# A change to a kernel

A Trainium2 kernel in raw Bass. Each change is traced through the code before it is run; then its result is given, and at the end why.

## The inputs

From the reference program:

~~~python
kernel_name = 'mk_perceiver_d1_seqx_r8_d314b1'
~~~

The reference program's inputs, by name, type and shape:

~~~text
x: float32 [16, 32, 512]
ctx_4096: float32 [16, 512, 512]
L0_xattn_x1_scale: float32 [1]
L0_xattn_x1_zp: float32 [1]
L0_xattn_x2_scale: float32 [1]
L0_xattn_x2_zp: float32 [1]
L0_attn_wq: float32 [512, 512]
L0_attn_bq: float32 [512]
L0_attn_wk: float32 [512, 512]
L0_attn_bk: float32 [512]
L0_attn_wv: float32 [512, 512]
L0_attn_bv: float32 [512]
L0_attn_wl: float32 [512, 512]
L0_attn_bl: float32 [512]
L0_ffn_A_w: float32 [512, 512]
L0_ffn_B_w: float32 [512, 512]
L0_ffn_Wq_w: float32 [16, 512]
L0_ffn_keys: float32 [64, 16]
~~~

## The kernel

This version passes the check below. Parts that the changes do not touch are left out, as marked.

~~~python
from contextlib import ExitStack
import concourse.bass as bass
from concourse import mybir
ALU = mybir.AluOpType
ACT = mybir.ActivationFunctionType
AX_X = mybir.AxisListType.X
F32 = mybir.dt.float32
BF16 = mybir.dt.bfloat16
F16 = mybir.dt.float16
U8 = mybir.dt.uint8
U32 = mybir.dt.uint32
P = 128
Q = 32
LN_EPS = 1e-5
CENTER = 128.0
NEG = -3.0e38
TOP_K = 16
S = Q // 2
CUT = 26
E_SCALE = 16384.0
SCALING = 2.0
RAW_SLOTS = 4
U8_SLOTS = 4
BF_SLOTS = 4
def view(ap, offset, dims):
    return bass.AP(ap.tensor, ap.offset + offset, [ap.ap[0]] + dims)
def build(nc, x, ctx, quant_in, biases_in, wqT, wkT, wvT, aT, bT, wrT, keysT, out):
    NB, L, D = x.shape
    TILES = NB * L // P
    BPT = P // L
    KC = D // P
    E, RD = keysT.shape[1], keysT.shape[0]
    RANK = aT.shape[1] // E
    H = 32
    HD = D // H
    LW = L + 1
    assert L == Q and H == Q and HD == 16 and ctx.shape == (NB, D, D)
    with ExitStack() as stack:
        def sb(name, shape, dt=F32):
            return stack.enter_context(nc.sbuf_tensor(name, shape, dt))
        def ps(name, shape, dt=F32):
            return stack.enter_context(nc.psum_tensor(name, shape, dt))
        def sem(name):
            return stack.enter_context(nc.semaphore(name))
# ... lines 45 to 78 left out
        sem_ctx_bf = sem("ctx_bf")
# ... lines 80 to 101 left out
        sem_ctx_bf_pool = sem("ctx_bf_pool")
# ... lines 103 to 115 left out
        sem_oT_ready = sem("oT_ready")
        sem_o_recip = sem("o_recip")
        sem_o_scaled = sem("o_scaled")
        sem_x2_ready = sem("x2_ready")
        sem_ln3_stats = sem("ln3_stats")
        sem_ln3_mean = sem("ln3_mean")
        sem_ln3_eps = sem("ln3_eps")
        sem_ln3_rstd = sem("ln3_rstd")
        sem_ln3_shift = sem("ln3_shift")
        sem_h3_ready = sem("h3_ready")
        sem_h3_transposed = sem("h3_transposed")
        sem_h3T_ready = sem("h3T_ready")
        sem_router_q_done = sem("router_q_done")
        sem_router_q_ready = sem("router_q_ready")
# ... lines 130 to 140 left out
        sem_z_done = sem("z_done")
        sem_z_gated = sem("z_gated")
        sem_zg_transposed = sem("zg_transposed")
        sem_zgT_ready = sem("zgT_ready")
        sem_out_done = sem("out_done")
        sem_y_ready = sem("y_ready")
        ctx_in = [sem(f"ctx_in{i}") for i in range(RAW_SLOTS)]
        def words(t):
            return t[:, :].bitcast(U32)
        wq, wk, wv, wa, wb = (sb(n, [P, KC, D]) for n in ("wq", "wk", "wv", "wa", "wb"))
        wr = sb("wr", [P, KC, RD])
# ... lines 152 to 161 left out
        minus_half = sb("minus_half", [P, 1])
        x_sb = sb("x_sb", [P, TILES, D])
        h1_u8 = sb("h1_u8", [P, 2, D], U8)
        q1_rowsum = sb("q1_rowsum", [P, TILES])
# ... lines 166 to 178 left out
        h2T = sb("h2T", [P, KC, P])
        q_sb, k_sb, v_sb = (sb(n, [P, D]) for n in ("q_sb", "k_sb", "v_sb"))
        q_pack = sb("q_pack", [P, H * Q * 2], BF16)
        k_pack = sb("k_pack", [P, H * Q * 2], BF16)
        k_pack_lo = sb("k_pack_lo", [P, H * Q], BF16)
        v_pack = sb("v_pack", [P, D * 2], BF16)
        v_lo = sb("v_lo", [P, D], BF16)
        qT = sb("qT", [P, Q * H * 2], BF16)
        kT = sb("kT", [P, Q * H * 2], BF16)
# ... lines 188 to 194 left out
        eT = qT[:, :].bitcast(F16)
        oT = probs
        o_recip = sb("o_recip", [P, H])
        vT = words(k_sb)
        attn = k_sb
        h3 = sb("h3", [P, D])
        h3T = sb("h3T", [P, KC, P])
# ... lines 202 to 208 left out
        gate_sum = sb("gate_sum", [P, 1])
        gate_recip = sb("gate_recip", [P, 1])
        zg = sb("zg", [P, D])
        zgT = sb("zgT", [P, KC, P])
        q1 = v_pack[:, :].rearrange("p (s d) -> p s d", s=2)
        h1 = probs[:, :, :].rearrange("p (s a) h -> p s (a h)", s=2)
        ps1 = ps("ps1", [P, 2, 512])
        ps_att = ps("ps_att", [P, Q, H])
        ps_a = ps("ps_a", [P, D])
        ps_b = ps("ps_b", [P, D])
        ps_t0 = ps("ps_t0", [P, 512])
        ps_t1 = ps("ps_t1", [P, 512])
        ps_t = [ps_t0, ps_t1]
        PW = 2 * BPT * LW
        x_dram = x.rearrange("b l d -> (b l) d").rearrange("(t p) d -> p t d", p=P)
        out_dram = out.rearrange("b l d -> (b l) d").rearrange("(t p) d -> p t d", p=P)
        ctx_dram = ctx.rearrange("n (p c) d -> n p (c d)", c=KC)
        chunked = lambda w: w.rearrange("(c p) n -> p c n", p=P)
        def centred(n):
            tile, b = n // BPT, n % BPT
            if tile >= 2:
                return sem_ctx_bf_pool, n - BPT + 1
            return (sem_ctx_bf_pool, 2 * tile + b + 1) if b < 2 else (sem_ctx_bf, 2 * tile + b - 1)
        def product_bank(step, tile):
            return (ps_a, ps_b)[(5 * tile + step) % 2]
        block = stack.enter_context(nc.Block())
        @block.sync
        def _(sp):
            def load_ctx(n):
                if n >= RAW_SLOTS:
                    sp.wait_ge(sem_ctx_u8, n - RAW_SLOTS + 1)
                sp.dma_start(raw[:, n % RAW_SLOTS, :], ctx_dram[n]).then_inc(ctx_in[n % RAW_SLOTS], 16)
            sp.dma_start(x_sb[:, 0, :], x_dram[:, 0, :]).then_inc(sem_x_in, 16)
            for n in range(BPT):
                load_ctx(n)
            sp.dma_start(x_sb[:, 1:, :], x_dram[:, 1:, :]).then_inc(sem_x_rest_in, 16)
            sp.dma_start(wq[:, :, :], chunked(wqT)).then_inc(sem_wq_in, 16)
            sp.dma_start(biases[:, :, :], biases_in.partition_broadcast(P)).then_inc(sem_biases_in, 16)
            sp.dma_start(wk[:, :, :], chunked(wkT)).then_inc(sem_wk_in, 16)
            sp.dma_start(wv[:, :, :], chunked(wvT)).then_inc(sem_wv_in, 16)
            for n in range(BPT, BPT + 4):
                load_ctx(n)
            sp.dma_start(wr[:, :, :], chunked(wrT)).then_inc(sem_router_in, 16)
            sp.dma_start(keys[:, :], keysT).then_inc(sem_router_in, 16)
            sp.dma_start(wa[:, :, :], chunked(aT)).then_inc(sem_a_in, 16)
            sp.dma_start(wb[:, :, :], chunked(bT)).then_inc(sem_b_in, 16)
            for n in range(BPT + 4, NB):
                load_ctx(n)
            for t in range(TILES):
                sp.wait_ge(sem_y_ready, t + 1)
                sp.dma_start(out_dram[:, t, :], x_sb[:, t, :]).then_inc(sem_y_out, 16)
            sp.wait_ge(sem_y_out, 16 * TILES)
        @block.gpsimd
        def _(pool):
# ... lines 263 to 271 left out
            def rsqrt(norm, t, mean_sem, eps_sem, rstd_sem):
                pool.wait_ge(mean_sem, t + 1)
                nc.gpsimd.tensor_scalar(var_eps[:, norm, t:t + 1], mean_var[:, norm, t, 1:2], LN_EPS, None,
                                        ALU.add).then_inc(eps_sem, 1)
                pool.wait_ge(eps_sem, t + 1)
                nc.gpsimd.tensor_tensor(rstd[:, norm, t:t + 1], var_eps[:, norm, t:t + 1], minus_half[:, :],
                                        ALU.pow).then_inc(rstd_sem, 1)
            def center_ctx(n):
                if n >= NB:
                    return
                pool.wait_ge(sem_ctx_u8, n + 1)
                if n >= BF_SLOTS:
                    pool.wait_ge(sem_stage1_done, n - BF_SLOTS + 1)
                nc.gpsimd.tensor_scalar(cbf[:, n % BF_SLOTS, :, :], cu8[:, n % U8_SLOTS, :], -CENTER, 1.0,
                                        ALU.add, ALU.mult).then_inc(sem_ctx_bf_pool, 1)
            def take_hi(t, src, hi, hi_sem, rest_sem):
                pool.wait_ge(hi_sem, t + 1)
                nc.gpsimd.tensor_tensor(src, src, hi, ALU.subtract).then_inc(rest_sem, 1)
            def make_lo(t, rest, mid, lo, rest_sem, mid_sem, lo_sem):
                pool.wait_ge(rest_sem, t + 1)
                pool.wait_ge(mid_sem, t + 1)
                nc.gpsimd.tensor_tensor(lo, rest, mid, ALU.subtract).then_inc(lo_sem, 1)
            def finish_norm_3(t):
                rsqrt(2, t, sem_ln3_mean, sem_ln3_eps, sem_ln3_rstd)
                pool.wait_ge(sem_ln3_rstd, t + 1)
                nc.gpsimd.tensor_scalar(ln3_shift[:, t:t + 1], mean_var[:, 2, t, 0:1], rstd[:, 2, t:t + 1], -1.0,
                                        ALU.mult, ALU.mult).then_inc(sem_ln3_shift, 1)
            def residual_2(t):
                pool.wait_ge(sem_o_recip, t + 1)
                pool.wait_ge(sem_v_diag, 2 * BPT * (t + 1))
                nc.gpsimd.tensor_tensor(attn[:, :].rearrange("p (h d) -> p h d", d=HD), oT[:, :, 0:HD],
                                        view(o_recip[:, :], 0, [[1, H], [0, HD]]), ALU.mult).then_inc(sem_o_scaled, 1)
                pool.wait_ge(sem_o_scaled, t + 1)
                nc.gpsimd.tensor_tensor(x_sb[:, t, :], attn[:, :], x_sb[:, t, :], ALU.add).then_inc(sem_x2_ready, 1)
            heads = lambda ap: ap.rearrange("p (h d) -> p h d", d=HD)
            rsqrt(0, 0, sem_ln1_mean, sem_ln1_eps, sem_ln1_rstd)
            nc.gpsimd.memset(words(qdiag), 0).then_inc(sem_q_zeros, 1)
            center_ctx(0)
            center_ctx(1)
            rsqrt(1, 0, sem_ln2_mean, sem_ln2_eps, sem_ln2_rstd)
            for t in range(1, TILES):
                rsqrt(0, t, sem_ln1_mean, sem_ln1_eps, sem_ln1_rstd)
            half_heads = [[HD * H // 2, 2], [HD, H // 2], [1, HD]]
            for t in range(TILES + 1):
                if t < TILES:
                    take_hi(t, heads(q_sb[:, :]), view(q_pack[:, :], 0, [[2 * Q, H], [2, HD]]), sem_q_hi, sem_q_rest)
                if t >= 1:
                    finish_norm_3(t - 1)
                if t == TILES:
                    break
                make_lo(t, heads(q_sb[:, :]), view(q_pack[:, :], Q, [[2 * Q, H], [2, HD]]),
                        view(q_pack[:, :], 1, [[2 * Q, H], [2, HD]]), sem_q_rest, sem_q_mid, sem_q_lo)
                take_hi(t, heads(k_sb[:, :]), view(k_pack[:, :], 0, [[2 * Q, H], [2, HD]]), sem_k_hi, sem_k_rest)
                make_lo(t, view(k_sb[:, :], 0, half_heads), view(k_pack[:, :], 1, [[H * Q, 2], [2 * Q, H // 2], [2, HD]]),
                        view(k_pack_lo[:, :], 2 * HD, [[1, 2], [2 * Q, H // 2], [2, HD]]),
                        sem_k_rest, sem_k_mid, sem_k_lo)
                if t == 0:
                    center_ctx(BPT)
                take_hi(t, v_sb[:, :], view(v_pack[:, :], 0, [[2, D]]), sem_v_hi, sem_v_rest)
                make_lo(t, v_sb[:, :], view(v_pack[:, :], 1, [[2, D]]), v_lo[:, :], sem_v_rest, sem_v_mid, sem_v_lo)
                if t == 0:
                    center_ctx(BPT + 1)
                else:
                    center_ctx(BPT * (t + 1) + 3)
                center_ctx(BPT * (t + 2))
                if t + 1 < TILES:
                    rsqrt(1, t + 1, sem_ln2_mean, sem_ln2_eps, sem_ln2_rstd)
                center_ctx(BPT * (t + 2) + 1)
                center_ctx(BPT * (t + 2) + 2)
                residual_2(t)
        @block.scalar
        def _(act):
            def quantise_x(t):
                act.wait_ge(sem_ln1_done, t + 1)
                if t == 0:
                    act.wait_ge(sem_recip, 1)
                if t >= 2:
                    act.wait_ge(sem_q1_ready, t - 1)
                nc.scalar.activation(h1_u8[:, t % 2, :], h1[:, t % 2, :], ACT.Identity, bias=sc_in[:, 1:2],
                                     scale=sc_recip[:, 0:1]).then_inc(sem_x_u8, 1)
            def quantise_ctx(n):
                if n >= NB:
                    return
                act.wait_ge(ctx_in[n % RAW_SLOTS], 16 * (n // RAW_SLOTS + 1))
                if n >= U8_SLOTS:
                    act.wait_ge(*centred(n - U8_SLOTS))
                nc.scalar.activation(cu8[:, n % U8_SLOTS, :], raw[:, n % RAW_SLOTS, :], ACT.Identity,
                                     bias=sc_in[:, 3:4], scale=sc_recip[:, 2:3]).then_inc(sem_ctx_u8, 1)
            def copy_h2T(t):
                act.wait_ge(sem_h2_transposed, t + 1)
                if t >= 1:
                    act.wait_ge(sem_v_done, t)
                nc.scalar.copy(h2T[:, :, :], ps_t1[:, :]).then_inc(sem_h2T_ready, 1)
            def hi_q(t):
                act.wait_ge(sem_q_biased, t + 1)
                if t >= 1:
                    act.wait_ge(sem_qT_ready, t)
                nc.scalar.copy(view(q_pack[:, :], 0, [[2 * Q, H], [Q + 1, 2], [2, HD]]),
                               view(q_sb[:, :], 0, [[HD, H], [0, 2], [1, HD]])).then_inc(sem_q_hi, 1)
            def mid_q(t):
                act.wait_ge(sem_q_rest, t + 1)
                nc.scalar.copy(view(q_pack[:, :], Q, [[2 * Q, H], [2, HD]]),
                               view(q_sb[:, :], 0, [[HD, H], [1, HD]])).then_inc(sem_q_mid, 1)
            def hi_k(t):
                act.wait_ge(sem_k_biased, t + 1)
                if t >= 1:
                    act.wait_ge(sem_eT_ready, 2 * t)
                    act.wait_ge(sem_kT_ready, 2 * t)
                nc.scalar.copy(view(k_pack[:, :], 0, [[2 * Q, H], [Q, 2], [2, HD]]),
                               view(k_sb[:, :], 0, [[HD, H], [0, 2], [1, HD]])).then_inc(sem_k_hi, 1)
            def hi_k_again(t):
                act.wait_ge(sem_k_hi, t + 1)
                nc.scalar.copy(view(k_pack_lo[:, :], 0, [[1, 2], [2 * Q, H // 2], [2, HD]]),
                               view(k_pack[:, :], 0, [[H * Q, 2], [2 * Q, H // 2], [2, HD]])).then_inc(sem_k_hi_again, 1)
            def mid_k(t):
                act.wait_ge(sem_k_rest, t + 1)
                nc.scalar.copy(view(k_pack[:, :], 1, [[2 * Q, H], [Q, 2], [2, HD]]),
                               view(k_sb[:, :], 0, [[HD, H], [0, 2], [1, HD]])).then_inc(sem_k_mid, 1)
            def hi_v(t):
                act.wait_ge(sem_v_biased, t + 1)
                if t >= 1:
                    act.wait_ge(sem_v_diag, 2 * BPT * t)
                nc.scalar.copy(view(v_pack[:, :], 0, [[2, D]]), v_sb[:, :]).then_inc(sem_v_hi, 1)
            def mid_v(t):
                act.wait_ge(sem_v_rest, t + 1)
                nc.scalar.copy(view(v_pack[:, :], 1, [[2, D]]), v_sb[:, :]).then_inc(sem_v_mid, 1)
            def exp_scores(t, part):
                half = slice(S * part, S * (part + 1))
                act.wait_ge(sem_s_shifted, 2 * t + part + 1)
                nc.scalar.activation(probs[:, half, :], probs[:, half, :], ACT.Exp,
                                     scale=HD ** -0.5).then_inc(sem_s_exp, 1)
                act.wait_ge(sem_s_exp, 2 * t + part + 1)
                act.wait_ge(sem_kT_ready, 2 * (t + 1))
                nc.scalar.activation(e_pack.rearrange("p (i h w) -> p i h w", h=H, w=2)[:, half, :, 0],
                                     probs[:, half, :], ACT.Copy, scale=E_SCALE).then_inc(sem_e_hi, 1)
            def apply_norm_3(t):
                act.wait_ge(sem_ln3_shift, t + 1)
                if t >= 1:
                    act.wait_ge(sem_h3_transposed, t)
                nc.scalar.activation(h3[:, :], x_sb[:, t, :], ACT.Identity, bias=ln3_shift[:, t:t + 1],
                                     scale=rstd[:, 2, t:t + 1]).then_inc(sem_h3_ready, 1)
            def copy_h3T(t):
                act.wait_ge(sem_h3_transposed, t + 1)
                if t >= 1:
                    act.wait_ge(sem_z_done, t)
                nc.scalar.copy(h3T[:, :, :], ps_t1[:, :]).then_inc(sem_h3T_ready, 1)
            def copy_router_q(t):
                act.wait_ge(sem_router_q_done, t + 1)
                if t >= 1:
                    act.wait_ge(sem_router_done, t)
                nc.scalar.copy(router_qT[:, :], ps_t0[0:RD, 0:P]).then_inc(sem_router_q_ready, 1)
            def exp_gates(t):
                act.wait_ge(sem_r_masked, t + 1)
                act.wait_ge(sem_r_negmax, t + 1)
                if t >= 1:
                    act.wait_ge(sem_gate_ready, t)
                nc.scalar.activation(r_exp[:, :, :], r_scores[:, :, :], ACT.Exp,
                                     bias=r_negmax[:, 0:1]).then_inc(sem_r_exp, 1)
            def copy_zgT(t):
                act.wait_ge(sem_zg_transposed, t + 1)
                if t >= 1:
                    act.wait_ge(sem_out_done, t)
                nc.scalar.copy(zgT[:, :, :], ps_t1[:, :]).then_inc(sem_zgT_ready, 1)
# ... lines 435 to 442 left out
            for t in range(TILES + 1):
# ... lines 444 to 455 left out
                    hi_k_again(t)
                if t >= 1:
                    copy_h3T(t - 1)
                if t < TILES:
                    mid_k(t)
                    if t == 0:
                        quantise_ctx(BPT + 2)
                    hi_v(t)
                if t == 0:
                    quantise_ctx(BPT + 3)
                else:
                    copy_router_q(t - 1)
                if t < TILES:
                    mid_v(t)
                if t >= 1:
                    exp_gates(t - 1)
                if t < TILES:
                    exp_scores(t, 0)
                if t >= 1:
                    copy_zgT(t - 1)
                if t < TILES:
                    exp_scores(t, 1)
                    if t == 0:
                        quantise_ctx(BPT * (t + 2))
                    quantise_ctx(BPT * (t + 2) + 1)
                    quantise_ctx(BPT * (t + 2) + 2)
                if t + 1 < TILES:
                    copy_h2T(t + 1)
        @block.vector
        def _(dve):
            def norm_stats(src, norm, t, stats_sem, mean_sem):
                nc.vector.bn_stats(stats[:, norm, t, :], src).then_inc(stats_sem, 1)
                dve.wait_ge(stats_sem, t + 1)
                nc.vector.bn_aggr(mean_var[:, norm, t, :], stats[:, norm, t, :]).then_inc(mean_sem, 1)
            def norm_apply(dst, src, norm, t, rstd_sem, done_sem):
                dve.wait_ge(rstd_sem, t + 1)
                nc.vector.tensor_scalar(dst, src, mean_var[:, norm, t, 0:1], rstd[:, norm, t:t + 1],
                                        ALU.subtract, ALU.mult).then_inc(done_sem, 1)
            def scalars():
                dve.wait_ge(sem_scalars_in, 16)
                nc.vector.reciprocal(sc_recip[:, :], sc_in[:, :]).then_inc(sem_recip, 1)
                nc.vector.tensor_scalar(sc_off[:, :], sc_in[:, 1:4:2], -1.0, CENTER,
                                        ALU.mult, ALU.add).then_inc(sem_consts, 1)
                nc.vector.tensor_tensor(sc_prod[:, :], sc_in[:, 0:1], sc_in[:, 2:3], ALU.mult).then_inc(sem_consts, 1)
                dve.wait_ge(sem_consts, 2)
                nc.vector.tensor_tensor(sc_row[:, :], sc_off[:, 1:2], sc_prod[:, :], ALU.mult).then_inc(sem_consts, 1)
                nc.vector.tensor_scalar(sc_base[:, :], sc_off[:, 0:1], float(D), None,
                                        ALU.mult).then_inc(sem_consts, 1)
            def center_q1(t):
                dve.wait_ge(sem_x_u8, t + 1)
                if t >= 2:
                    dve.wait_ge(sem_q1_transposed, t - 1)
                nc.vector.tensor_scalar(q1[:, t % 2, :], h1_u8[:, t % 2, :], CENTER, None, ALU.subtract, ALU.add,
                                        accum_out=q1_rowsum[:, t:t + 1]).then_inc(sem_q1_ready, 1)
            def copy_q1T(t):
                dve.wait_ge(sem_q1_transposed, t + 1)
                if t == 0:
                    dve.wait_ge(sem_ones_q1, 1)
                src = ps_t[t % 2][:, 0:D // 2].bitcast(BF16).rearrange("p (c b l) -> p c b l", c=KC, l=L)
                nc.vector.tensor_copy(q1T[:, t, :, :, 0:L], src).then_inc(sem_q1T_ready, 1)
            def center_ctx(n):
                if n >= NB:
                    return
                dve.wait_ge(sem_ctx_u8, n + 1)
                if n >= BF_SLOTS:
                    dve.wait_ge(sem_stage1_done, n - BF_SLOTS + 1)
                nc.vector.tensor_scalar(cbf[:, n % BF_SLOTS, :, :], cu8[:, n % U8_SLOTS, :], CENTER, None,
                                        ALU.subtract).then_inc(sem_ctx_bf, 1)
            def finish_product(t):
                dve.wait_ge(sem_stage1_done, BPT * (t + 1))
                ones_col = view(ps1[:, 0, :], L, [[512, 2], [LW, 2 * BPT]])
                nc.vector.tensor_scalar(colsum[:, :].rearrange("p (k g) -> p k g", k=2), ones_col, sc_off[:, 0:1],
                                        None, ALU.mult).then_inc(sem_colsum_scaled, 1)
                dve.wait_ge(sem_colsum_scaled, t + 1)
                if t >= 1:
                    dve.wait_ge(sem_y1_transposed, t)
                for k in range(2):
                    G = 2 * BPT
                    nc.vector.tensor_tensor(
                        y1T[:, 2 * k:2 * k + 2, :].rearrange("p c n -> p (c n)").rearrange("p (g l) -> p g l", l=L),
                        view(ps1[:, k, :], 0, [[LW, G], [1, L]]),
                        view(colsum[:, :], G * k, [[1, G], [0, L]]), ALU.add).then_inc(sem_y1_ready, 1)
            def residual_1(t):
                dve.wait_ge(sem_y1_transposed, t + 1)
                dve.wait_ge(sem_x_shifted, t + 1)
                nc.vector.scalar_tensor_tensor(out=x_sb[:, t, :], in0=ps_t0[:, :], scalar=sc_prod[:, 0:1],
                                               in1=x_sb[:, t, :], op0=ALU.mult, op1=ALU.add).then_inc(sem_x1_ready, 1)
                dve.wait_ge(sem_x1_ready, t + 1)
                norm_stats(x_sb[:, t, :], 1, t, sem_ln2_stats, sem_ln2_mean)
            def norm_2(t):
                if t >= 1:
                    dve.wait_ge(sem_h2_transposed, t)
                norm_apply(h2[:, :], x_sb[:, t, :], 1, t, sem_ln2_rstd, sem_h2_ready)
            def bias_q(t):
                dve.wait_ge(sem_q_done, t + 1)
                if t == 0:
                    dve.wait_ge(sem_biases_in, 16)
                if t >= 1:
                    dve.wait_ge(sem_q_lo, t)
                nc.vector.tensor_tensor(q_sb[:, :], product_bank(0, t)[:, :], biases[:, 0, :], ALU.add).then_inc(sem_q_biased, 1)
            def bias_k(t):
                dve.wait_ge(sem_k_done, t + 1)
                if t >= 1:
                    dve.wait_ge(sem_x2_ready, t)
                nc.vector.tensor_tensor(k_sb[:, :], product_bank(1, t)[:, :], biases[:, 1, :], ALU.add).then_inc(sem_k_biased, 1)
            def bias_v(t):
                dve.wait_ge(sem_v_done, t + 1)
                if t >= 1:
                    dve.wait_ge(sem_v_lo, t)
                nc.vector.tensor_tensor(v_sb[:, :], product_bank(2, t)[:, :], biases[:, 2, :], ALU.add).then_inc(sem_v_biased, 1)
            def transpose_q(t):
                dve.wait_ge(sem_q_mid, t + 1)
                dve.wait_ge(sem_q_lo, t + 1)
                if t >= 1:
                    dve.wait_ge(sem_context_done, t)
                nc.vector.transpose(words(qT).rearrange("p (i h) -> p h i", h=H),
                                    words(q_pack).rearrange("p (h r) -> p h r", r=Q)).then_inc(sem_qT_ready, 1)
            def place_q(t, quadrants):
                dve.wait_ge(sem_qT_ready, t + 1)
                if t == 0:
                    dve.wait_ge(sem_q_zeros, 1)
                if t >= 1:
                    dve.wait_ge(sem_scores_done, 2 * t)
                for j in quadrants:
                    rows = slice(Q * j, Q * j + Q)
                    nc.vector.tensor_copy(
                        words(qdiag).rearrange("p (i m) -> p i m", m=P)[rows, :, Q * j:Q * j + Q],
                        words(qT).rearrange("p (i h) -> p i h", h=H)[rows]).then_inc(sem_q_diag, 1)
            def spread_k(t):
                dve.wait_ge(sem_k_mid, t + 1)
                dve.wait_ge(sem_k_lo, t + 1)
                dve.wait_ge(sem_k_hi_again, t + 1)
                if t >= 1:
                    dve.wait_ge(sem_scores_done, 2 * t)
                nc.vector.transpose(words(kT).rearrange("p (i h) -> p h i", h=H),
                                    words(k_pack).rearrange("p (h r) -> p h r", r=Q)).then_inc(sem_kT_ready, 1)
                nc.vector.transpose(words(kT_lo).rearrange("p (i h) -> p h i", h=H // 2),
                                    words(k_pack_lo).rearrange("p (h r) -> p h r", r=Q)).then_inc(sem_kT_ready, 1)
            def spread_v(t):
                dve.wait_ge(sem_v_mid, t + 1)
                dve.wait_ge(sem_k_lo, t + 1)
                nc.vector.transpose(vT.rearrange("p (i d) -> p d i", d=HD),
                                    words(v_pack).rearrange("p (h d) -> p d h", d=HD)).then_inc(sem_vT_ready, 1)
                dve.wait_ge(sem_vT_ready, t + 1)
                if t == 0:
                    dve.wait_ge(sem_v_ones, BPT)
                if t >= 1:
                    dve.wait_ge(sem_context_done, t)
                for j in range(BPT):
                    rows = slice(Q * j, Q * j + Q)
                    nc.vector.tensor_copy(
                        words(vdiag).rearrange("p (i m) -> p i m", m=P)[rows, :, Q * j:Q * j + HD],
                        vT.rearrange("p (i d) -> p i d", d=HD)[rows]).then_inc(sem_v_diag, 1)
            def spread_v_lo(t):
                dve.wait_ge(sem_v_lo, t + 1)
                for j in range(BPT):
                    rows = slice(Q * j, Q * j + Q)
                    nc.vector.transpose(
                        words(vdiag_lo).rearrange("p (i m) -> p m i", m=P // 2)[rows, Q * j // 2:(Q * j + HD) // 2, :],
                        words(v_lo).rearrange("p (h d) -> p d h", d=HD // 2)[rows]).then_inc(sem_v_diag, 1)
            def softmax_shift(t, part):
                half = slice(S * part, S * (part + 1))
                dve.wait_ge(sem_scores_done, 2 * t + part + 1)
                nc.vector.tensor_reduce(s_max[:, half], ps_att[:, half, :], AX_X, ALU.max).then_inc(sem_s_max, 1)
                dve.wait_ge(sem_s_max, 2 * t + part + 1)
                nc.vector.tensor_tensor(probs[:, half, :], ps_att[:, half, :],
                                        view(s_max[:, :], S * part, [[1, S], [0, H]]),
                                        ALU.subtract).then_inc(sem_s_shifted, 1)
            def transpose_probs(t, part):
                dve.wait_ge(sem_e_hi, 2 * t + part + 1)
                values = slice(S * H * part, S * H * (part + 1))
                halves = e_pack.rearrange("p (n w) -> p n w", w=2)
                nc.vector.scalar_tensor_tensor(out=halves[:, values, 1],
                                               in0=probs[:, :, :].rearrange("p i h -> p (i h)")[:, values],
                                               scalar=E_SCALE, in1=halves[:, values, 0], op0=ALU.mult,
                                               op1=ALU.subtract).then_inc(sem_e_lo, 1)
                dve.wait_ge(sem_e_lo, 2 * t + part + 1)
                dve.wait_ge(sem_q_diag, BPT * (t + 1))
                nc.vector.transpose(words(qT)[:, values], words(k_pack)[:, values]).then_inc(sem_eT_ready, 1)
            def transpose_context(t):
                dve.wait_ge(sem_context_done, t + 1)
                nc.vector.transpose(oT[:, :, :], view(ps_att[:, 0, :], 0, [[1, H], [H, Q]])).then_inc(sem_oT_ready, 1)
                dve.wait_ge(sem_oT_ready, t + 1)
                nc.vector.reciprocal(o_recip[:, :], oT[:, :, HD]).then_inc(sem_o_recip, 1)
            def norm_3(t):
                dve.wait_ge(sem_x2_ready, t + 1)
                norm_stats(x_sb[:, t, :], 2, t, sem_ln3_stats, sem_ln3_mean)
            def choose_experts(t):
                dve.wait_ge(sem_router_done, t + 1)
                if t >= 1:
                    dve.wait_ge(sem_r_exp, t)
                nc.vector.tensor_copy(r_scores[:, 0, :], ps_t0[:, 2 * P:2 * P + E]).then_inc(sem_r_copied, 1)
                dve.wait_ge(sem_r_copied, t + 1)
                nc.vector.max(r_top[:, 0, :], r_scores[:, 0, :]).then_inc(sem_r_top8, 1)
                dve.wait_ge(sem_r_top8, t + 1)
                nc.vector.match_replace(r_rest[:, :], r_top[:, 0, :], r_scores[:, 0, :], NEG).then_inc(sem_r_first8, 1)
                nc.vector.tensor_scalar(r_negmax[:, :], r_top[:, 0, 0:1], -1.0, None, ALU.mult).then_inc(sem_r_negmax, 1)
                dve.wait_ge(sem_r_first8, t + 1)
                nc.vector.max(r_top[:, 1, :], r_rest[:, :]).then_inc(sem_r_next8, 1)
                dve.wait_ge(sem_r_next8, t + 1)
                nc.vector.match_replace(r_scores[:, 1, :], r_top[:, 1, :], r_rest[:, :], NEG).then_inc(sem_r_masked, 1)
            def gates(t):
                dve.wait_ge(sem_r_exp, t + 1)
                nc.vector.tensor_tensor(gate[:, :], r_exp[:, 0, :], r_exp[:, 1, :], ALU.subtract)\
                    .then_inc(sem_gate_ready, 1)
                dve.wait_ge(sem_gate_ready, t + 1)
                nc.vector.tensor_reduce(gate_sum[:, :], gate[:, :], AX_X, ALU.add).then_inc(sem_gate_sum, 1)
                dve.wait_ge(sem_gate_sum, t + 1)
                nc.vector.reciprocal(gate_recip[:, :], gate_sum[:, :]).then_inc(sem_gate_recip, 1)
            def gate_z(t):
                dve.wait_ge(sem_z_done, t + 1)
                if t >= 1:
                    dve.wait_ge(sem_zg_transposed, t)
                nc.vector.scalar_tensor_tensor(
                    out=zg[:, :].rearrange("p (e r) -> p e r", e=E),
                    in0=product_bank(3, t + 1)[:, :].rearrange("p (e r) -> p e r", e=E), scalar=SCALING, in1=view(gate[:, :], 0, [[1, E], [0, RANK]]), op0=ALU.mult,
                    op1=ALU.mult).then_inc(sem_z_gated, 1)
            def residual_3(t):
                dve.wait_ge(sem_out_done, t + 1)
                dve.wait_ge(sem_gate_recip, t + 1)
                nc.vector.scalar_tensor_tensor(out=x_sb[:, t, :], in0=product_bank(4, t + 1)[:, :], scalar=gate_recip[:, 0:1],
                                               in1=x_sb[:, t, :], op0=ALU.mult, op1=ALU.add).then_inc(sem_y_ready, 1)
            def norm_1(t):
                if t >= 2:
                    dve.wait_ge(sem_x_u8, t - 1)
                norm_apply(h1[:, t % 2, :], x_sb[:, t, :], 0, t, sem_ln1_rstd, sem_ln1_done)
            def shift_x(t):
                dve.wait_ge(sem_q1_ready, t + 1)
                if t == 0:
                    dve.wait_ge(sem_consts, 4)
                nc.vector.tensor_scalar(row_term[:, t:t + 1], q1_rowsum[:, t:t + 1], sc_base[:, 0:1], sc_row[:, 0:1],
                                        ALU.add, ALU.mult).then_inc(sem_row_scale, 1)
                dve.wait_ge(sem_row_scale, t + 1)
                nc.vector.tensor_scalar(x_sb[:, t, :], x_sb[:, t, :], row_term[:, t:t + 1], None,
                                        ALU.add).then_inc(sem_x_shifted, 1)
            scalars()
            dve.wait_ge(sem_x_in, 16)
            norm_stats(x_sb[:, 0, :], 0, 0, sem_ln1_stats, sem_ln1_mean)
            norm_1(0)
            center_q1(0)
            shift_x(0)
            copy_q1T(0)
            nc.vector.memset(words(vdiag), 0).then_inc(sem_v_zeros, 1)
            nc.vector.memset(words(vdiag_lo), 0).then_inc(sem_v_zeros, 1)
            dve.wait_ge(sem_v_zeros, 2)
            for j in range(BPT):
                nc.vector.memset(view(vdiag[Q * j:Q * j + Q, :], 2 * (Q * j + HD), [[2 * P, Q]]), 1.0)\
                    .then_inc(sem_v_ones, 1)
            center_ctx(2)
            center_ctx(3)
            finish_product(0)
            residual_1(0)
            norm_2(0)
            dve.wait_ge(sem_x_rest_in, 16)
            for t in range(1, TILES):
                norm_stats(x_sb[:, t, :], 0, t, sem_ln1_stats, sem_ln1_mean)
            norm_1(1)
            norm_1(2)
            center_q1(1)
            norm_1(3)
            center_q1(2)
            for t in range(TILES + 1):
                if t < TILES:
                    bias_q(t)
                if t >= 1:
                    norm_3(t - 1)
                if t < TILES:
                    if t == 0:
                        copy_q1T(1)
                        copy_q1T(2)
                        center_q1(3)
                    bias_k(t)
                    if t == 0:
                        copy_q1T(3)
                        for u in range(1, TILES):
                            shift_x(u)
                    transpose_q(t)
                    place_q(t, (0, 1))
                    bias_v(t)
                    place_q(t, (2, 3))
                    spread_k(t)
                if t >= 1:
                    choose_experts(t - 1)
                    gates(t - 1)
                    gate_z(t - 1)
                else:
                    center_ctx(BPT + 2)
                if t < TILES:
                    softmax_shift(t, 0)
                    spread_v(t)
                    softmax_shift(t, 1)
                if t == 0:
                    center_ctx(BPT + 3)
                if t + 1 < TILES:
                    finish_product(t + 1)
                if t < TILES:
                    spread_v_lo(t)
                    transpose_probs(t, 0)
                if t + 1 < TILES:
                    residual_1(t + 1)
                if t < TILES:
                    transpose_probs(t, 1)
                if t + 1 < TILES:
                    norm_2(t + 1)
                if t >= 1:
                    residual_3(t - 1)
                if t < TILES:
                    transpose_context(t)
        @block.tensor
        def _(pe):
            def transpose_q1(t):
                pe.wait_ge(sem_q1_ready, t + 1)
                if t == 0:
                    pe.wait_ge(sem_identity_bf, 1)
                if t == 1:
                    pe.wait_ge(sem_h2T_ready, 1)
                if t == 2:
                    pe.wait_ge(sem_x1_ready, 1)
                if t == 3:
                    pe.wait_ge(sem_q1T_ready, 2)
                dst = ps_t[t % 2][:, 0:D // 2].bitcast(BF16)
                for c in range(KC):
                    last = nc.tensor.transpose(dst[:, c * P:(c + 1) * P], q1[:, t % 2, c::KC], ident_bf[:, :])
                last.then_inc(sem_q1_transposed, 1)
            def product(t):
                pe.wait_ge(sem_q1T_ready, t + 1)
                if t >= 1:
                    pe.wait_ge(sem_y1_ready, 2 * t)
                for b in range(BPT):
                    n = BPT * t + b
                    pe.wait_ge(*centred(n))
                    for m in range(KC):
                        col = (m % 2) * BPT * LW + b * LW
                        for c in range(KC):
                            last = nc.tensor.matmul(ps1[:, m // 2, col:col + LW],
                                                    cbf[:, n % BF_SLOTS, c, m * P:(m + 1) * P],
                                                    q1T[:, t, c, b, :], start=(c == 0), stop=(c == KC - 1))
                    last.then_inc(sem_stage1_done, 1)
            def transpose_y1(t):
                pe.wait_ge(sem_y1_ready, 2 * (t + 1))
                if t == 0:
                    pe.wait_ge(sem_identity, 1)
                    pe.wait_ge(sem_q1T_ready, 1)
                if t == 1:
                    pe.wait_ge(sem_q1T_ready, TILES)
                if t >= 2:
                    pe.wait_ge(sem_r_copied, t - 1)
                for c in range(KC):
                    last = nc.tensor.transpose(ps_t0[:, c * P:(c + 1) * P], y1T[:, c, :], ident[:, :])
                last.then_inc(sem_y1_transposed, 1)
            def transpose_rows(src, ready, done, t):
                pe.wait_ge(ready, t + 1)
                for c in range(KC):
                    last = nc.tensor.transpose(ps_t1[:, c * P:(c + 1) * P], src[:, c * P:(c + 1) * P], ident[:, :])
                last.then_inc(done, 1)
            def project(dst, aT, w, done, chunks=range(KC)):
                for c in chunks:
                    last = nc.tensor.matmul(dst[:, :], aT[:, c, :], w[:, c, :], start=(c == 0), stop=(c == KC - 1))
                if c == KC - 1:
                    last.then_inc(done, 1)
            def qkv(t):
# ... lines 817 to 819 left out
                if t >= 2:
                    pe.wait_ge(sem_z_gated, t - 1)
                project(product_bank(0, t), h2T, wq, sem_q_done)
                if t == 0:
# ... lines 824 to 839 left out
            def router_q(t):
                pe.wait_ge(sem_h3T_ready, t + 1)
                if t == 0:
                    pe.wait_ge(sem_router_in, 32)
                pe.wait_ge(sem_x1_ready, min(t + 2, TILES))
                if t >= 1:
                    pe.wait_ge(sem_r_copied, t)
                for c in range(KC):
                    last = nc.tensor.matmul(ps_t0[0:RD, 0:P], wr[:, c, :], h3T[:, c, :], start=(c == 0),
                                            stop=(c == KC - 1))
                last.then_inc(sem_router_q_done, 1)
            def router_scores(t):
                pe.wait_ge(sem_router_q_ready, t + 1)
                nc.tensor.matmul(ps_t0[:, 2 * P:2 * P + E], router_qT[:, :], keys[:, :], start=True,
                                 stop=True).then_inc(sem_router_done, 1)
            def scores(t):
                pe.wait_ge(sem_q_diag, BPT * (t + 1))
                pe.wait_ge(sem_kT_ready, 2 * (t + 1))
                if t >= 1:
                    pe.wait_ge(sem_oT_ready, t)
                for i in range(Q):
                    q_hm = view(qdiag[:, :], 2 * P * i, [[2, P]])
                    q_lh = view(qdiag[:, :], 2 * P * i + 1, [[2, P]])
                    nc.tensor.matmul(ps_att[:, i, :], q_hm, view(kT[:, :], 2 * H * i, [[2, H]]), start=True, stop=False)
                    nc.tensor.matmul(ps_att[:, i, :], q_hm, view(kT[:, :], 2 * H * i + 1, [[2, H]]), start=False,
                                     stop=False)
                    last = nc.tensor.matmul(ps_att[:, i, :].rearrange("p (w h) -> p w h", w=2), q_lh,
                                            view(kT_lo[:, :], H * i, [[1, 2], [2, H // 2]]), start=False, stop=True)
                    if (i + 1) % S == 0:
                        last.then_inc(sem_scores_done, 1)
            def context(t, first, end):
                if first == 0:
                    pe.wait_ge(sem_v_diag, 2 * BPT * (t + 1))
                e_halves = eT.rearrange("p (i h w) -> p i h w", h=H, w=2)
                for i in range(first, end):
                    if i % S == 0:
                        pe.wait_ge(sem_eT_ready, 2 * t + i // S + 1)
                    e_hi, e_lo = e_halves[:, i, :, 0], e_halves[:, i, :, 1]
                    v_hi = view(vdiag[:, :], 2 * P * i, [[2, P]])
                    v_mid = view(vdiag[:, :], 2 * P * i + 1, [[2, P]])
                    nc.tensor.matmul(ps_att[:, i, :], v_hi, e_hi, start=True, stop=False)
                    nc.tensor.matmul(ps_att[:, i, :], v_hi, e_lo, start=False, stop=False)
                    nc.tensor.matmul(ps_att[:, i, :], v_mid, e_hi, start=False, stop=False)
                    nc.tensor.matmul(ps_att[:, i, :], v_mid, e_lo, start=False, stop=False)
                    last = nc.tensor.matmul(ps_att[:, i, :], vdiag_lo[:, P * i:P * (i + 1)], e_hi, start=False,
                                            stop=True)
                if end == Q:
                    last.then_inc(sem_context_done, 1)
            def bottleneck(t):
                router_q(t)
                if t == 0:
                    pe.wait_ge(sem_a_in, 16)
                if t + 1 < TILES:
                    pe.wait_ge(sem_k_biased, t + 2)
                else:
                    pe.wait_ge(sem_y_ready, t)
                project(product_bank(3, t + 1), h3T, wa, sem_z_done, range(0, 1))
                router_scores(t)
                project(product_bank(3, t + 1), h3T, wa, sem_z_done, range(1, KC))
            def output(t):
                pe.wait_ge(sem_zgT_ready, t + 1)
                if t == 0:
                    pe.wait_ge(sem_b_in, 16)
                if t + 1 < TILES:
                    pe.wait_ge(sem_v_biased, t + 2)
                project(product_bank(4, t + 1), zgT, wb, sem_out_done)
            transpose_q1(0)
            product(0)
            transpose_y1(0)
            transpose_rows(h2, sem_h2_ready, sem_h2_transposed, 0)
            for t in range(TILES + 1):
                if t < TILES:
                    qkv(t)
                else:
                    pe.wait_ge(sem_zgT_ready, t - 1)
                    transpose_rows(h3, sem_h3_ready, sem_h3_transposed, t - 1)
                if t >= 1:
                    bottleneck(t - 1)
                if t < TILES:
                    scores(t)
                if t + 1 < TILES:
                    product(t + 1)
                if t >= 1:
                    pe.wait_ge(sem_h3T_ready, t)
                    transpose_rows(zg, sem_z_gated, sem_zg_transposed, t - 1)
                    output(t - 1)
                if t + 1 < TILES:
                    transpose_y1(t + 1)
                if t < TILES:
                    context(t, 0, CUT)
                if t + 1 < TILES:
                    if t >= 1:
                        pe.wait_ge(sem_zgT_ready, t)
                    else:
                        pe.wait_ge(sem_q1T_ready, TILES)
                    transpose_rows(h2, sem_h2_ready, sem_h2_transposed, t + 1)
                if t < TILES:
                    context(t, CUT, Q)
_PLAIN = ["x", "ctx_4096"]
_QUANT = ["L0_xattn_x1_scale", "L0_xattn_x1_zp", "L0_xattn_x2_scale", "L0_xattn_x2_zp"]
_BIASES = ["L0_attn_bq", "L0_attn_bk", "L0_attn_bv"]
_TRANSPOSED = ["L0_attn_wq", "L0_attn_wk", "L0_attn_wv", "L0_ffn_A_w", "L0_ffn_B_w", "L0_ffn_Wq_w", "L0_ffn_keys"]
def kernel(**inputs):
    import numpy as _np
    import concourse.bacc as _bacc
    from concourse import mybir as _mybir
    from concourse.bass_utils import run_bass_kernel_spmd as _run
    nc = _bacc.Bacc("TRN2", target_bir_lowering=False, num_devices=1)
    arrays, args = {}, []
    laid = [(n, _np.asarray(inputs[n])) for n in _PLAIN]
    laid.append(("quant", _np.concatenate([_np.asarray(inputs[n]) for n in _QUANT])))
    laid.append(("biases", _np.stack([_np.asarray(inputs[n]) for n in _BIASES])))
    laid += [(n, _np.asarray(inputs[n]).T) for n in _TRANSPOSED]
    for name, a in laid:
        a = _np.ascontiguousarray(a)
        arrays[f"in_{name}_dram"] = a
        args.append(nc.dram_tensor(f"in_{name}_dram", a.shape, _mybir.dt.from_np(a.dtype), kind="ExternalInput").ap())
    out = nc.dram_tensor("out_0_dram", inputs["x"].shape, _mybir.dt.float32, kind="ExternalOutput").ap()
    build(nc, *args, out)
    r = _run(nc, [arrays], core_ids=[0])
    return r.results[0]["out_0_dram"]
~~~

## The check

Each version is built for the chip and then run in the instruction-level simulator with its race detector on. The run must end, and the outputs must be finite and agree with the reference within bounds. A version can fail by a data race, a semaphore race, a deadlock, NaN or inf, wrong values, a read of memory that it has not written, or a refusal by the build. The simulator fills memory that was never written with NaN and refuses most reads of bytes that still belong to an earlier tile.

## Change 1, to the kernel above

~~~diff
--- before.py
+++ after.py
@@ -224,11 +224,10 @@
         out_dram = out.rearrange("b l d -> (b l) d").rearrange("(t p) d -> p t d", p=P)
         ctx_dram = ctx.rearrange("n (p c) d -> n p (c d)", c=KC)
         chunked = lambda w: w.rearrange("(c p) n -> p c n", p=P)
+        vector_centres = (2, 3, BPT + 2)
         def centred(n):
-            tile, b = n // BPT, n % BPT
-            if tile >= 2:
-                return sem_ctx_bf_pool, n - BPT + 1
-            return (sem_ctx_bf_pool, 2 * tile + b + 1) if b < 2 else (sem_ctx_bf, 2 * tile + b - 1)
+            by_vector = sum(m <= n for m in vector_centres)
+            return (sem_ctx_bf, by_vector) if n in vector_centres else (sem_ctx_bf_pool, n + 1 - by_vector)
         def product_bank(step, tile):
             return (ps_a, ps_b)[(5 * tile + step) % 2]
         block = stack.enter_context(nc.Block())
@@ -315,12 +314,13 @@
             for t in range(TILES + 1):
                 if t < TILES:
                     take_hi(t, heads(q_sb[:, :]), view(q_pack[:, :], 0, [[2 * Q, H], [2, HD]]), sem_q_hi, sem_q_rest)
-                if t >= 1:
+                if t == TILES:
                     finish_norm_3(t - 1)
-                if t == TILES:
                     break
                 make_lo(t, heads(q_sb[:, :]), view(q_pack[:, :], Q, [[2 * Q, H], [2, HD]]),
                         view(q_pack[:, :], 1, [[2 * Q, H], [2, HD]]), sem_q_rest, sem_q_mid, sem_q_lo)
+                if t >= 1:
+                    finish_norm_3(t - 1)
                 take_hi(t, heads(k_sb[:, :]), view(k_pack[:, :], 0, [[2 * Q, H], [2, HD]]), sem_k_hi, sem_k_rest)
                 make_lo(t, view(k_sb[:, :], 0, half_heads), view(k_pack[:, :], 1, [[H * Q, 2], [2 * Q, H // 2], [2, HD]]),
                         view(k_pack_lo[:, :], 2 * HD, [[1, 2], [2 * Q, H // 2], [2, HD]]),
@@ -328,17 +328,17 @@
                 if t == 0:
                     center_ctx(BPT)
                 take_hi(t, v_sb[:, :], view(v_pack[:, :], 0, [[2, D]]), sem_v_hi, sem_v_rest)
+                if t == 0:
+                    center_ctx(BPT + 1)
                 make_lo(t, v_sb[:, :], view(v_pack[:, :], 1, [[2, D]]), v_lo[:, :], sem_v_rest, sem_v_mid, sem_v_lo)
-                if t == 0:
-                    center_ctx(BPT + 1)
-                else:
-                    center_ctx(BPT * (t + 1) + 3)
+                center_ctx(BPT * (t + 1) + 3)
                 center_ctx(BPT * (t + 2))
                 if t + 1 < TILES:
                     rsqrt(1, t + 1, sem_ln2_mean, sem_ln2_eps, sem_ln2_rstd)
                 center_ctx(BPT * (t + 2) + 1)
                 center_ctx(BPT * (t + 2) + 2)
-                residual_2(t)
+                if t < TILES - 1:
+                    residual_2(t)
         @block.scalar
         def _(act):
             def quantise_x(t):
@@ -471,10 +471,12 @@
                     exp_gates(t - 1)
                 if t < TILES:
                     exp_scores(t, 0)
-                if t >= 1:
+                if t >= 1 and t != TILES - 1:
                     copy_zgT(t - 1)
                 if t < TILES:
                     exp_scores(t, 1)
+                if t == TILES - 1:
+                    copy_zgT(t - 1)
                     if t == 0:
                         quantise_ctx(BPT * (t + 2))
                     quantise_ctx(BPT * (t + 2) + 1)
@@ -591,11 +593,12 @@
                                     words(k_pack).rearrange("p (h r) -> p h r", r=Q)).then_inc(sem_kT_ready, 1)
                 nc.vector.transpose(words(kT_lo).rearrange("p (i h) -> p h i", h=H // 2),
                                     words(k_pack_lo).rearrange("p (h r) -> p h r", r=Q)).then_inc(sem_kT_ready, 1)
-            def spread_v(t):
+            def transpose_v(t):
                 dve.wait_ge(sem_v_mid, t + 1)
                 dve.wait_ge(sem_k_lo, t + 1)
                 nc.vector.transpose(vT.rearrange("p (i d) -> p d i", d=HD),
                                     words(v_pack).rearrange("p (h d) -> p d h", d=HD)).then_inc(sem_vT_ready, 1)
+            def place_v(t):
                 dve.wait_ge(sem_vT_ready, t + 1)
                 if t == 0:
                     dve.wait_ge(sem_v_ones, BPT)
@@ -637,6 +640,13 @@
                 nc.vector.transpose(oT[:, :, :], view(ps_att[:, 0, :], 0, [[1, H], [H, Q]])).then_inc(sem_oT_ready, 1)
                 dve.wait_ge(sem_oT_ready, t + 1)
                 nc.vector.reciprocal(o_recip[:, :], oT[:, :, HD]).then_inc(sem_o_recip, 1)
+            def residual_2(t):
+                dve.wait_ge(sem_o_recip, t + 1)
+                nc.vector.tensor_tensor(attn[:, :].rearrange("p (h d) -> p h d", d=HD), oT[:, :, 0:HD],
+                                        view(o_recip[:, :], 0, [[1, H], [0, HD]]), ALU.mult).then_inc(sem_o_scaled, 1)
+                dve.wait_ge(sem_o_scaled, t + 1)
+                nc.vector.tensor_tensor(x_sb[:, t, :], attn[:, :], x_sb[:, t, :], ALU.add).then_inc(sem_x2_ready, 1)
+                dve.wait_ge(sem_x2_ready, t + 1)
             def norm_3(t):
                 dve.wait_ge(sem_x2_ready, t + 1)
                 norm_stats(x_sb[:, t, :], 2, t, sem_ln3_stats, sem_ln3_mean)
@@ -717,7 +727,7 @@
             for t in range(TILES + 1):
                 if t < TILES:
                     bias_q(t)
-                if t >= 1:
+                if 1 <= t < TILES:
                     norm_3(t - 1)
                 if t < TILES:
                     if t == 0:
@@ -727,8 +737,6 @@
                     bias_k(t)
                     if t == 0:
                         copy_q1T(3)
-                        for u in range(1, TILES):
-                            shift_x(u)
                     transpose_q(t)
                     place_q(t, (0, 1))
                     bias_v(t)
@@ -736,16 +744,19 @@
                     spread_k(t)
                 if t >= 1:
                     choose_experts(t - 1)
+                if t < TILES:
+                    transpose_v(t)
+                if 1 <= t and t != TILES - 1:
                     gates(t - 1)
                     gate_z(t - 1)
-                else:
+                if t == 0:
                     center_ctx(BPT + 2)
+                    for u in range(1, TILES):
+                        shift_x(u)
                 if t < TILES:
                     softmax_shift(t, 0)
-                    spread_v(t)
+                    place_v(t)
                     softmax_shift(t, 1)
-                if t == 0:
-                    center_ctx(BPT + 3)
                 if t + 1 < TILES:
                     finish_product(t + 1)
                 if t < TILES:
@@ -757,10 +768,17 @@
                     transpose_probs(t, 1)
                 if t + 1 < TILES:
                     norm_2(t + 1)
-                if t >= 1:
+                if t == TILES - 1:
+                    gates(t - 1)
+                    gate_z(t - 1)
+                elif t >= 1:
                     residual_3(t - 1)
                 if t < TILES:
                     transpose_context(t)
+                if t == TILES - 1:
+                    residual_2(t)
+                    norm_stats(x_sb[:, t, :], 2, t, sem_ln3_stats, sem_ln3_mean)
+                    residual_3(t - 1)
         @block.tensor
         def _(pe):
             def transpose_q1(t):
@@ -919,7 +937,7 @@
                     scores(t)
                 if t + 1 < TILES:
                     product(t + 1)
-                if t >= 1:
+                if t >= 1 and t != TILES - 1:
                     pe.wait_ge(sem_h3T_ready, t)
                     transpose_rows(zg, sem_z_gated, sem_zg_transposed, t - 1)
                     output(t - 1)
@@ -933,8 +951,13 @@
                     else:
                         pe.wait_ge(sem_q1T_ready, TILES)
                     transpose_rows(h2, sem_h2_ready, sem_h2_transposed, t + 1)
+                elif t < TILES:
+                    pe.wait_ge(sem_h3T_ready, t)
+                    transpose_rows(zg, sem_z_gated, sem_zg_transposed, t - 1)
                 if t < TILES:
                     context(t, CUT, Q)
+                if t == TILES - 1:
+                    output(t - 1)
 _PLAIN = ["x", "ctx_4096"]
 _QUANT = ["L0_xattn_x1_scale", "L0_xattn_x1_zp", "L0_xattn_x2_scale", "L0_xattn_x2_zp"]
 _BIASES = ["L0_attn_bq", "L0_attn_bk", "L0_attn_bv"]
~~~

### Trace

1. The diff, hunk by hunk.
   - `centred`: ctx buffers 2, 3 and 6 belong to `sem_ctx_bf`, all others to `sem_ctx_bf_pool`.
   - gpsimd: `finish_norm_3` moves after the q `make_lo`. `center_ctx(BPT + 1)` moves before the v `make_lo`. `center_ctx(BPT * (t + 1) + 3)` becomes unconditional. `residual_2` is skipped at the last tile.
   - scalar: `copy_zgT` moves for t = TILES - 1, and the three `quantise_ctx` lines now stand beneath `if t == TILES - 1:`.
   - vector: `spread_v` splits into `transpose_v` and `place_v`. `residual_2` is added for the last tile. `shift_x(u)` moves later. `center_ctx(BPT + 3)` is removed. `gates`, `gate_z` and `residual_3` move at the last tile.
   - tensor: the zg transpose and `output` move at t = TILES - 1.

2. Sizes. `HD == 16` with H = 32 gives D = 512 and KC = 4. L = 32 gives BPT = 4. The branches `if t == 3` and `KC`-wide slices do not fix TILES alone, but `transpose_q1` names t = 0..3 and `norm_1(3)`, `center_q1(3)`, `copy_q1T(3)` are the last, so TILES = 4 and NB = 16. All three slot counts are 4.

3. `centred` by hand. n = 0, 1: pool 1, 2. n = 2, 3: vector 1, 2. n = 4: pool 5 - 2 = 3. n = 5: pool 4. n = 6: vector 3. n = 7: pool 8 - 3 = 5. n = 8: pool 6. n = 15: pool 13. The gpsimd calls run 0, 1 before the loop; then 4, 5, 7, 8, 9, 10 at t = 0; then 11, 12, 13, 14 at t = 1; then 15 at t = 2, where 16 and above return. That is 13 pool increments in ascending order. The vector calls are 2, 3 and 6. Does the mapping name the wrong count anywhere? No: each rank agrees with its call order.

4. Pool centring of 7 at t = 0. It waits `sem_ctx_u8` at 8 and, since n >= BF_SLOTS, `sem_stage1_done` at 4, which product(0) gives. `quantise_ctx(7)` waits centred(3), that is `sem_ctx_bf` at 2, met by the vector's `center_ctx(3)` before its loop. So pool passes 7 and moves on to `center_ctx(BPT * (t + 2))` = `center_ctx(8)`.

5. What feeds `center_ctx(8)`? It needs `pool.wait_ge(sem_ctx_u8, 9)`. The only increment of that semaphore in the printed code is at the end of `quantise_ctx`. Before the change, scalar at t = 0 ran, after `exp_scores(0, 1)`:
   - `if t == 0: quantise_ctx(BPT * (t + 2))`, n = 8;
   - `quantise_ctx(BPT * (t + 2) + 1)`, n = 9;
   - `quantise_ctx(BPT * (t + 2) + 2)`, n = 10.

   At t = 1 the last two gave 13 and 14; at t = 2 and 3 they returned.

6. The context lines of the diff keep their deep indentation, while the line above them is now `if t == TILES - 1:` followed by `copy_zgT(t - 1)`. So all three calls sit in that body. At t = 3 the inner `if t == 0` is false, and the others give n = 21 and 22, where `if n >= NB: return` ends them. Thus buffers 8, 9, 10, 13 and 14 are never quantised by the printed calls. At t = 0 the body does not run.

7. Could a left-out scalar line raise the count to 9 in time? Lines 435 to 442 and 444 to 455 are left out. The printed order at t = 0 was 6, 7, then 8. Each `center_ctx` wait on `sem_ctx_u8` is for n + 1, so the passing version needs the calls in ascending order, which puts only 0..5 before 6 in the hidden lines. The buffers 11, 12 and 15 have no printed call, so they fit the hidden head of later trips. After the change the count through trip t = 0 is 8. Hidden lines of t = 1 could only help if scalar gets there.

8. Does scalar reach t = 1? Its last call at t = 0 is `copy_h2T(1)`, with `act.wait_ge(sem_h2_transposed, 2)`. That comes from `transpose_rows(h2, sem_h2_ready, sem_h2_transposed, 1)`, which waits `sem_h2_ready` at 2. `norm_2(1)` gives that after `dve.wait_ge(sem_ln2_rstd, 2)`. The increment is in gpsimd's `rsqrt(1, 1, ...)`, and that call stands after `center_ctx(8)` in the same program. Pool waits for scalar, scalar for tensor, tensor for vector, vector for pool. The cycle is closed. Even past it, the total of 16 quantisations would be 11, below the 12 that `center_ctx(11)` asks for.

9. Is anything met earlier at t = 0? The moved `shift_x(u)` for u = 1..3 still precedes `residual_1(1)`, which waits `sem_x_shifted` at 2. It reads `q1_rowsum` under `sem_q1_ready`, with `center_q1(3)` issued before. This closes.

10. `transpose_v(0)` now comes before `softmax_shift(0, 0)`. It writes `vT`, which is `words(k_sb)`. The pool's last read of `k_sb` is `make_lo`, counted by `sem_k_lo`, and that `make_lo` itself waited for `mid_k`. Its `sem_v_mid` wait needs `mid_v`, which follows `quantise_ctx(7)`; step 4 shows that one is met. `place_v` keeps the `sem_vT_ready` and `sem_v_ones` waits.

11. `center_ctx(5)` before the v `make_lo` waits `sem_ctx_u8` at 6 and `sem_stage1_done` at 2. By the ascending order in step 7 the sixth quantisation precedes `quantise_ctx(6)`, and product(0) supplies the other. product(1) waits centred(7), pool 5, which pool delivers before it blocks. So `finish_product(1)` and `residual_1(1)` run and vector stops at `norm_2(1)`.

12. The last-tile pieces. Vector's `residual_2(3)` drops the wait on `sem_v_diag`, but `sem_o_recip` follows `transpose_context`, behind `sem_context_done`, and `context` itself waited `sem_v_diag`; the copies are vector's own. Vector `gate_z(2)` comes before the zg transpose, `copy_zgT(2)` and `output(2)`, in a consistent direction. Part of `qkv` is left out, so `sem_h3_transposed` for these trips is not fully visible. None of this is reached.

13. Weighing. The moved quantisation is a certain fault on every schedule: pool stands at `sem_ctx_u8` >= 9 with 8 given, during t = 0. No printed access before it lost its ordering, and the `u8` count cannot be filled by a later buffer because scalar is itself blocked. The run is expected to stop in a deadlock; the residual doubt lies in the hidden scalar lines.

Verdict before the run: it deadlocks (chance of passing: 2 in 100).

### Result

The version deadlocked.

~~~text
DeadlockException: Deadlock detected!
simulate(): machine quiescent with 43 timeline(s) still parked — deadlock:
  core 0 I-1441: parked on SemWait { wait: SyncWait { sync_type: semaphore, id: 144, ant_name: Some("h2_ready"), wait_mode: sem_ge_imm, wait_value: Some(2), wait_reg: None }, receive_overhead_ns: 29 }
  core 0 I-1458: parked on DeviceA
~~~

## Trying a fix

Steps 6 and 8 found this fault. The message's I-1441, parked on h2_ready at 2, is step 8's tensor transpose of tile 1. The three quantise_ctx lines swallowed by `if t == TILES - 1:` must run again for every t below TILES. The second message line is cut.

~~~diff
--- before.py
+++ after.py
@@ -478,4 +478,5 @@
                 if t == TILES - 1:
                     copy_zgT(t - 1)
+                if t < TILES:
                     if t == 0:
                         quantise_ctx(BPT * (t + 2))
~~~

Trip 0 again quantises buffers 8, 9 and 10, so pool passes sem_ctx_u8 at 9 and reaches rsqrt(1, 1). Trip 1 supplies 13 and 14. The late copy_zgT stays. The main risk is the left-out scalar order: if apply_norm_3(t - 1) precedes mid_q(t), the moved finish_norm_3 closes another cycle at t = 1. The printed last-tile handoffs agree in direction, so a pass is likelier than not. Chance of passing: 77 in 100.

The patched version passed the check.

The pass confirms that the three calls under `if t < TILES:` close the deadlock and that no second fault showed. The patch cures the fault and adds no wait beyond those inside the restored calls; the late `copy_zgT` and the rest of the change stay. The forecast's risk over `apply_norm_3` and `mid_q` was a guess at left-out lines, and no such cycle appeared. The moved hunks were not tested singly, and the patched version was not run on a chip.

## Why change 1 failed

The deciding rule comes from the code: a `wait_ge` ends only when its semaphore has reached the count, so any increments still missing must come from instructions that are already issued and still to complete, or that can still be reached. Before the change the three calls stood under `if t < TILES:`, the first of them within its own `if t == 0:`, after `exp_scores(t, 1)`, so trips 0 and 1 issued their increments ahead of `copy_h2T(t + 1)`.

A chip would hang too (not run): the Trainium skill, under "Debugging Trainium Hangs", names unsatisfiable semaphore waits as a cause.

The trace in hindsight. The verdict was right, by the real cause. Step 6 decided it, reading the indentation under the new `if`; step 8 closed the cycle. The recounts hold: 13 pool increments, n = 21 and 22, 11 of 16 quantisations. Step 7 rested on left-out scalar lines, inferring six earlier quantisations; the results agree. Step 12 left `qkv` open. The patched version keeps every other hunk, so the simulator accepts the moved `shift_x`, the `spread_v` split and the last-tile moves together; for a chip that settles nothing.

To carry over. When a new `if` is inserted just above lines that already sit one level deeper, re-read which condition owns them now, and count the increments that a later wait on another engine still needs.
